# A change to a kernel

A Trainium2 kernel in Tile for eight cores. Each change is traced through the code before it is run; then its result is given, and at the end why.

## The inputs

From the reference program:

~~~python
kernel_name = 'mk_xattn_ffn_d1_seqx_r8_02c0a2'
~~~

The reference program's inputs, by name, type and shape, before any split over the cores:

~~~text
x: bfloat16 [4, 256, 128]
ctx_512: bfloat16 [4, 64, 64]
L0_xattn_Wk: bfloat16 [128, 128]
L0_xattn_bk: bfloat16 [128]
L0_xattn_Wq: bfloat16 [128, 128]
L0_xattn_bq: bfloat16 [128]
L0_xattn_Wv: bfloat16 [128, 128]
L0_xattn_bv: bfloat16 [128]
L0_xattn_Wck: bfloat16 [64, 128]
L0_xattn_bck: bfloat16 [128]
L0_xattn_Wcq: bfloat16 [128, 128]
L0_xattn_bcq: bfloat16 [128]
L0_xattn_Wcv: bfloat16 [64, 128]
L0_xattn_bcv: bfloat16 [128]
L0_xattn_Wp: bfloat16 [128, 128]
L0_xattn_bp: bfloat16 [128]
L0_ffn_Wr: bfloat16 [128, 32]
L0_ffn_br: bfloat16 [32]
L0_ffn_Wg_s: bfloat16 [128, 64]
L0_ffn_bg_s: bfloat16 [64]
L0_ffn_Wu_s: bfloat16 [128, 64]
L0_ffn_bu_s: bfloat16 [64]
L0_ffn_Wd_s: bfloat16 [64, 128]
L0_ffn_bd_s: bfloat16 [128]
L0_ffn_Wg: bfloat16 [32, 128, 64]
L0_ffn_bg: bfloat16 [32, 64]
L0_ffn_Wu: bfloat16 [32, 128, 64]
L0_ffn_bu: bfloat16 [32, 64]
L0_ffn_Wd: bfloat16 [32, 64, 128]
L0_ffn_bd: bfloat16 [32, 128]
~~~

## The kernel

This version passes the check below.

~~~python
import ml_dtypes
import numpy as np
from concourse import bass, mybir
from concourse.libnrt import PhysicalAddress, get_dma_mask_from_physical
from concourse.replica_groups import logical_to_physical_core_id
ACT = mybir.ActivationFunctionType
ALU = mybir.AluOpType
AX = mybir.AxisListType
BF = mybir.dt.bfloat16
F32 = mybir.dt.float32
NE = 8
EPS = 1e-5
P_ = "L0_xattn_"
F_ = "L0_ffn_"
def input_shard_spec():
    batch = ("core_a", "core_b")
    return {"x": (batch, None, None), "ctx_512": (batch, None, None)}
def parity_table():
    t = np.zeros((8, 128, 320), np.float32)
    for r in range(8):
        a = r % 2
        t[r, :, 0:128] = np.eye(128) * (1 - a)
        t[r, :, 128:256] = np.eye(128) * a
        pp, q = np.arange(64)[:, None], np.arange(64)[None, :]
        t[r, 0:64, 256:320] = pp <= q
        t[r, 64:128, 256:320] = pp <= q - (1 - a)
    return t.astype(ml_dtypes.bfloat16)
def static_table():
    t = np.zeros((128, 132), np.float32)
    t[:, 0:128] = np.eye(128)
    for hh in range(4):
        t[:, 128 + hh] = (np.arange(128) % 32) // 8 == hh
    return t.astype(ml_dtypes.bfloat16)
def chunk_table():
    return np.kron(np.eye(16), np.ones((1, 128))).astype(ml_dtypes.bfloat16)
def kernel(tc, ins, outs):
    nc = tc.nc
    PE, V, A, G, SP = nc.tensor, nc.vector, nc.scalar, nc.gpsimd, nc.sync
    out = outs[0]
    ptab = nc.inline_tensor(parity_table(), name="ptab")
    stab = nc.inline_tensor(static_table(), name="stab")
    ctab = nc.inline_tensor(chunk_table(), name="ctab")
    X, F = (lambda n: ins[P_ + n]), (lambda n: ins[F_ + n])
    with (
        tc.sbuf_pool(name="w", bufs=1) as wp,
        tc.psum_pool(name="ps", bufs=3) as ps,
        tc.psum_pool(name="pm", bufs=1) as pm,
        tc.manual_schedule(),
    ):
        def sb(shape, name, dt=BF):
            return wp.tile(shape, dt, name=name)
        def load(eng, src, shape, name):
            t = sb(shape, name)
            eng.dma_start(out=t[:], in_=src)
            return t
        def mm(o, l, r, start=True, stop=True, **kw):
            return PE.matmul(o, lhsT=l, rhs=r, start=start, stop=stop, **kw)
        def stile(name):
            return ps.tile([128, 1024], F32, name=name, tag="s")
        x_sb = load(SP, ins["x"][0].rearrange("(p a) c -> p a c", a=2), [128, 2, 128], "x_sb")
        A.preload_act_table_set("natural_log_exp_and_others")
        ctx = load(A, ins["ctx_512"][0], [64, 64], "ctx")
        wck = load(A, X("Wck")[:, :], [64, 128], "wck")
        wq = load(A, X("Wq")[:, :], [128, 128], "wq")
        wk = load(A, X("Wk")[:, :], [128, 128], "wk")
        wcq = load(A, X("Wcq")[:, :], [128, 128], "wcq")
        st = load(G, stab[:, :], [128, 132], "st")
        pid = SP.partition_id()
        ct = load(SP, ptab[bass.ds(pid, 1), :, :].rearrange("o p f -> p (o f)"), [128, 320], "ct")
        rows = sb([1, 1184], "rows")
        R = {}
        off = 0
        for n, k in [(P_ + "bq", 128), (P_ + "bk", 128), (P_ + "bcq", 128), (P_ + "bck", 128),
                     (P_ + "bv", 128), (P_ + "bcv", 128), (P_ + "bp", 128),
                     (F_ + "br", 32), (F_ + "bg_s", 64), (F_ + "bu_s", 64), (F_ + "bd_s", 128)]:
            R[n] = rows[:, off : off + k]
            off += k
        def load_row(n):
            G.dma_start(out=R[n], in_=ins[n].rearrange("(o n) -> o n", o=1))
        for n in ("bq", "bk", "bcq", "bck", "bv", "bcv"):
            load_row(P_ + n)
        wv = load(SP, X("Wv")[:, :], [128, 128], "wv")
        wcv = load(SP, X("Wcv")[:, :], [64, 128], "wcv")
        wpj = load(SP, X("Wp")[:, :], [128, 128], "wpj")
        wg = load(SP, F("Wg").rearrange("e c i -> c e i"), [128, 32, 64], "wg")
        wu = load(SP, F("Wu").rearrange("e c i -> c e i"), [128, 32, 64], "wu")
        wr = load(SP, F("Wr")[:, :], [128, 32], "wr")
        wgs = load(SP, F("Wg_s")[:, :], [128, 64], "wgs")
        wus = load(SP, F("Wu_s")[:, :], [128, 64], "wus")
        wd = load(SP, F("Wd").rearrange("e i c -> (e i) c").rearrange("(p k) c -> p k c", k=16), [128, 16, 128], "wd")
        wds = load(SP, F("Wd_s")[:, :], [64, 128], "wds")
        bgu = sb([128, 2, 16], "bgu")
        for z, n in enumerate(("bg", "bu")):
            G.dma_start(out=bgu[:, z, :], in_=F(n).rearrange("e i -> (e i)").rearrange("(p k) -> p k", k=16))
        s16 = load(G, ctab[:, :], [16, 2048], "s16")
        load_row(P_ + "bp")
        for n in ("br", "bg_s", "bu_s", "bd_s"):
            load_row(F_ + n)
        bd4 = sb([128, 128], "bd4")
        G.dma_start(out=bd4[:], in_=F("bd")[:, :].unsqueeze(1).to_broadcast([32, 4, 128]))
        G.tensor_scalar(bd4[:], bd4[:], 0.25, None, op0=ALU.mult)
        ident = st[:, 0:128]
        hm = st[:, 128:132]
        S0, S1 = ct[:, 0:128], ct[:, 128:256]
        mask = ct[:, 256:320]
        ones = sb([1, 256], "ones")
        V.memset(ones[:], 1.0)
        ones1 = ones[:, 0:128]
        epst = sb([128, 1], "epst", F32)
        V.memset(epst[:], EPS)
        P = sb([128, 16, 4, 64], "P")
        Pc = sb([128, 16, 64], "Pc")
        va = sb([128, 2, 16, 9], "va")
        vca = sb([128, 8, 2, 9], "vca")
        V.memset(va[:, :, :, 8:9], 1.0)
        V.memset(vca[:], 0.0)
        V.memset(vca[0:64, :, 0, 8:9], 1.0)
        V.memset(vca[64:128, :, 1, 8:9], 1.0)
        V.memset(P[:, :, 2, :], 0.0)
        st6 = sb([128, 2, 6], "st6", F32)
        mv = sb([128, 2, 2], "mv", F32)
        for a in range(2):
            V.bn_stats(st6[:, a, :], x_sb[:, a, :])
        for a in range(2):
            V.bn_aggr(mv[:, a, :], st6[:, a, :])
        lnv = sb([128, 2], "lnv", F32)
        rstd = sb([128, 2], "rstd", F32)
        A.activation(lnv[:], mv[:, :, 1], ACT.Ln, bias=epst[:])
        A.activation(rstd[:], lnv[:], ACT.Exp, scale=-0.5)
        ctp = pm.tile([64, 64], BF, name="ctp", tag="m")
        PE.transpose(ctp[:], ctx[:], ident[0:64, 0:64])
        ctxT = sb([64, 2, 64], "ctxT")
        V.tensor_copy(ctxT[:], ctp[:].unsqueeze(1).to_broadcast([64, 2, 64]))
        hmf = sb([128, 4], "hmf", F32)
        V.tensor_copy(hmf[:], hm)
        xn = sb([128, 2, 128], "xn")
        for a in range(2):
            V.tensor_scalar(xn[:, a, :], x_sb[:, a, :], mv[:, a, 0:1], rstd[:, a : a + 1], op0=ALU.subtract, op1=ALU.mult)
        pr1 = stile("pr1")
        pr2 = stile("pr2")
        qp, kp = pr1[:, 0:128], pr1[:, 512:768]
        qcp, vp = pr2[:, 0:128], pr2[:, 512:768]
        mm(qp, R[P_ + "bq"], ones1, True, False)
        mm(kp, R[P_ + "bk"], ones[:], True, False)
        mm(qcp, R[P_ + "bcq"], ones1, True, False)
        xtp = pm.tile([128, 2, 128], F32, name="xtp", tag="m")
        for o in range(2):
            mm(xtp[:, o, :], xn[:, 0, :], (S0, S1)[o], True, False)
            mm(xtp[:, o, :], xn[:, 1, :], (S1, S0)[o], False, True)
        xnT = sb([128, 2, 2, 64], "xnT")
        V.tensor_copy(xnT[:, :, 0, :], xtp[:, 0, :].rearrange("p (j q) -> p j q", j=2))
        A.copy(xnT[:, :, 1, :], xtp[:, 1, :].rearrange("p (j q) -> p j q", j=2))
        xq = xnT[:, :, 0, :]
        mm(qp, wq[:], xq, False, True)
        mm(kp, wk[:], xnT[:].rearrange("p a b c -> p (a b c)"), False, True)
        mm(qcp, wcq[:], xq, False, True)
        qbd = sb([128, 4, 128], "qbd")
        V.tensor_tensor(qbd[:, 0:3], qp.unsqueeze(1).to_broadcast([128, 3, 128]),
                        hm[:, 0:3].unsqueeze(2).to_broadcast([128, 3, 128]), op=ALU.mult)
        A.activation(qbd[:, 3, :], qp, ACT.Copy, scale=hmf[:, 3:4])
        kT = sb([128, 256], "kT")
        A.copy(kT[:], kp)
        qcT = sb([128, 128], "qcT")
        A.copy(qcT[:], qcp)
        kcp = pm.tile([128, 64], F32, name="kcp", tag="m")
        mm(kcp[:], R[P_ + "bck"], ones[:, 0:64], True, False)
        mm(kcp[:], wck[:], ctxT[:, 0, :], False, True)
        kcbd = sb([128, 4, 64], "kcbd")
        V.tensor_tensor(kcbd[:], kcp[:].unsqueeze(1).to_broadcast([128, 4, 64]),
                        hm.unsqueeze(2).to_broadcast([128, 4, 64]), op=ALU.mult)
        scale = float(np.float32(1.0 / np.sqrt(8)))
        def rows_of(g):
            return slice(32 * g, 32 * g + 32)
        def banks(tiles, g):
            return tiles[g // 2][:, 512 * (g % 2) : 512 * (g % 2) + 512].rearrange("p (h s q) -> p h s q", h=4, s=2)
        sA = [stile("sA0"), stile("sA1")]
        for g in range(4):
            mm(banks(sA, g)[:, :, 0, :], kT[rows_of(g), 0:128], qbd[rows_of(g), :, 0:64])
        for g in range(4):
            mm(banks(sA, g)[:, :, 1, :], kT[rows_of(g), 128:256], qbd[rows_of(g), :, 64:128])
        for j in range(2):
            mm(vp[:, 128 * j : 128 * j + 128], ones1, R[P_ + "bv"], True, False)
            mm(vp[:, 128 * j : 128 * j + 128], xnT[:, j, :, :].rearrange("p a b -> p (a b)"), wv[:], False, True)
        V.tensor_copy(va[:, :, :, 0:8], vp.rearrange("p (j h d) -> p j h d", j=2, h=16))
        vcp = pm.tile([128, 128], F32, name="vcp", tag="m")
        mm(vcp[:], ones1, R[P_ + "bcv"], True, False)
        mm(vcp[:], ctxT[:].rearrange("p a b -> p (a b)"), wcv[:], False, True)
        for half in range(2):
            pr = slice(64 * half, 64 * half + 64)
            V.tensor_copy(vca[pr, :, half, 0:8], vcp[pr, :].rearrange("p (j two d) -> p j two d", j=8, two=2)[:, :, half, :])
        def expp(t, half):
            A.activation(P[:, 8 * half : 8 * half + 8, 0:4:3, :],
                         t[:].rearrange("p (h s q) -> p h s q", h=8, s=2), ACT.Exp, scale=scale)
        for half in range(2):
            expp(sA[half], half)
            pv = P[:, 8 * half : 8 * half + 8, 0:4:3, :]
            V.tensor_tensor(pv, pv, mask.unsqueeze(1).unsqueeze(1).to_broadcast([128, 8, 2, 64]), op=ALU.mult)
        sB = [stile("sB0"), stile("sB1")]
        for half in range(2):
            for g in (2 * half, 2 * half + 1):
                mm(banks(sB, g)[:, :, 0, :], kT[rows_of(g), 0:128], qbd[rows_of(g), :, 64:128])
            for j in range(2):
                for g in (2 * half, 2 * half + 1):
                    mm(banks(sB, g)[:, 2 * j : 2 * j + 2, 1, :],
                       kcbd[rows_of(g), 2 * j : 2 * j + 2, :].rearrange("p a b -> p (a b)"), qcT[rows_of(g), :])
            sv = sB[half][:].rearrange("p (h s q) -> p h s q", h=8, s=2)
            hs = slice(8 * half, 8 * half + 8)
            A.activation(P[:, hs, 1, :], sv[:, :, 0, :], ACT.Exp, scale=scale)
            A.activation(Pc[:, hs, :], sv[:, :, 1, :], ACT.Exp, scale=scale)
        bank = pm.tile([128, 512], F32, name="bank", tag="x1")
        x1p, shg, shu, rp = bank[:, 0:128], bank[0:64, 128:256], bank[0:64, 256:384], bank[:, 384:512]
        def acc(o, l, r, start=False):
            mm(o, l, r, start, True, skip_group_check=True)
        acc(x1p, S0, x_sb[:, 0, :], True)
        acc(x1p, S1, x_sb[:, 1, :])
        acc(x1p, ones1, R[P_ + "bp"])
        ys = pm.tile([128, 2, 16, 9], F32, name="ys", tag="m")
        for h in range(16):
            acc(ys[:, 0, h, :], P[:, h, 2:4, :].rearrange("p a b -> p (a b)"), va[:, 1, h, :], h == 0)
        for half in range(2):
            for h in range(8 * half, 8 * half + 8):
                acc(ys[:, 0, h, :], P[:, h, 0:2, :].rearrange("p a b -> p (a b)"), va[:, 0, h, :])
            for pr in range(4 * half, 4 * half + 4):
                acc(ys[:, 1, 2 * pr : 2 * pr + 2, :].rearrange("p a b -> p (a b)"), Pc[:, 2 * pr : 2 * pr + 2, :].rearrange("p a b -> p (a b)"),
                    vca[:, pr, :, :].rearrange("p a b -> p (a b)"))
        rec = sb([128, 2, 16], "rec", F32)
        V.reciprocal(rec[:], ys[:, :, :, 8])
        yn = sb([128, 2, 16, 8], "yn")
        V.tensor_tensor(yn[:], ys[:, :, :, 0:8], rec[:].unsqueeze(3).to_broadcast([128, 2, 16, 8]), op=ALU.mult)
        ytp = pm.tile([128, 128], F32, name="ytp", tag="m")
        mm(ytp[:], yn[:, 0].rearrange("p a b -> p (a b)"), ident, True, False)
        mm(ytp[:], yn[:, 1].rearrange("p a b -> p (a b)"), ident, False, True)
        yT = sb([128, 128], "yT")
        V.tensor_copy(yT[:], ytp[:])
        acc(x1p, yT[:], wpj[:])
        s6 = sb([128, 6], "s6", F32)
        mv2 = sb([128, 2], "mv2", F32)
        V.bn_stats(s6[:], x1p)
        V.bn_aggr(mv2[:], s6[:])
        ln2 = sb([128, 1], "ln2", F32)
        rs2 = sb([128, 1], "rs2", F32)
        A.activation(ln2[:], mv2[:, 1:2], ACT.Ln, bias=epst[:])
        A.activation(rs2[:], ln2[:], ACT.Exp, scale=-0.5)
        A.preload_act_table_set("silu_and_others")
        btp = pm.tile([16, 2, 128], F32, name="btp", tag="m")
        bT = sb([16, 2, 128], "bT")
        for z in range(2):
            mm(btp[:, z, :], bgu[:, z, :], ident)
        V.tensor_copy(bT[:], btp[:])
        gu = []
        def gu_tile(c):
            t = stile("gu%d" % c)
            gu.append(t)
            for z in range(2):
                acc(t[:, 512 * z : 512 * z + 512], bT[:, z, :], s16[:, 512 * c : 512 * c + 512], True)
        for c in range(3):
            gu_tile(c)
        xn2 = sb([128, 128], "xn2")
        V.tensor_scalar(xn2[:], x1p, mv2[:, 0:1], rs2[:], op0=ALU.subtract, op1=ALU.mult)
        xt2 = pm.tile([128, 128], BF, name="xt2", tag="m")
        PE.transpose(xt2[:], xn2[:], ident)
        xT = sb([128, 128], "xT")
        V.tensor_copy(xT[:], xt2[:])
        lg = pm.tile([128, 32], F32, name="lg", tag="m")
        mm(lg[:], ones1, R[F_ + "br"], True, False)
        mm(lg[:], xT[:], wr[:], False, True)
        wgf = wg[:].rearrange("p e i -> p (e i)").rearrange("p (q k) -> p k q", k=16)
        wuf = wu[:].rearrange("p e i -> p (e i)").rearrange("p (q k) -> p k q", k=16)
        sil = sb([128, 16, 128], "sil")
        su = sb([128, 16, 128], "su")
        act = sb([128, 16, 128], "act")
        def fl(z, c):
            return z[:, 4 * c : 4 * c + 4, :].rearrange("p a b -> p (a b)")
        def gate_up(c):
            for z, w in enumerate((wgf, wuf)):
                for kk in range(4):
                    acc(gu[c][:, 512 * z + 128 * kk : 512 * z + 128 * kk + 128], w[:, 4 * c + kk, :], xT[:])
        def silu(c):
            A.activation(fl(sil, c), gu[c][:, 0:512], ACT.Silu)
        def su_mul(c):
            V.tensor_tensor(fl(su, c), fl(sil, c), gu[c][:, 512:1024], op=ALU.mult)
        th = sb([128, 32], "th", F32)
        A.activation(th[:], lg[:], ACT.Tanh, scale=0.5)
        top = sb([128, 8], "top", F32)
        V.max(top[:], lg[:])
        rest = sb([128, 32], "rest", F32)
        V.match_replace(rest[:], top[:], lg[:], -3.0e38)
        sel = sb([128, 32], "sel", F32)
        V.tensor_scalar(sel[:], rest[:], -1.0e38, None, op0=ALU.is_le)
        wun = sb([128, 32, 4], "wun")
        ssum = sb([128, 1], "ssum", F32)
        V.scalar_tensor_tensor(wun[:], th[:].unsqueeze(2).to_broadcast([128, 32, 4]), 1.0,
                               sel[:].unsqueeze(2).to_broadcast([128, 32, 4]), op0=ALU.add, op1=ALU.mult)
        gate_up(0)
        silu(0)
        gate_up(1)
        silu(1)
        wtp = pm.tile([128, 128], BF, name="wtp", tag="m")
        PE.transpose(wtp[:], wun[:].rearrange("p a b -> p (a b)"), ident)
        wbc = sb([128, 128], "wbc")
        V.tensor_copy(wbc[:], wtp[:])
        su_mul(0)
        def w_mul(c):
            V.tensor_tensor(act[:, 4 * c : 4 * c + 4, :], su[:, 4 * c : 4 * c + 4, :],
                            wbc[:].unsqueeze(1).to_broadcast([128, 4, 128]), op=ALU.mult)
        gate_up(2)
        silu(2)
        gu_tile(3)
        acc(shg, R[F_ + "bg_s"], ones1)
        acc(shg, wgs[:], xT[:])
        acc(shu, R[F_ + "bu_s"], ones1)
        acc(shu, wus[:], xT[:])
        gate_up(3)
        w_mul(0)
        su_mul(1)
        w_mul(1)
        ssil = sb([64, 128], "ssil")
        A.activation(ssil[:], shg, ACT.Silu)
        silu(3)
        sact = sb([64, 128], "sact")
        V.tensor_tensor(sact[:], ssil[:], shu, op=ALU.mult)
        acc(x1p, ones1, R[F_ + "bd_s"])
        acc(x1p, sact[:], wds[:])
        base = sb([128, 128], "base", F32)
        A.copy(base[:], x1p)
        acc(rp, wbc[:], bd4[:])
        def down(c):
            for k in range(4 * c, 4 * c + 4):
                acc(rp, act[:, k, :], wd[:, k, :])
        down(0)
        down(1)
        su_mul(2)
        w_mul(2)
        down(2)
        rinv = sb([128, 1], "rinv", F32)
        V.reduce_sum(ssum[:], wun[:, :, 0], axis=AX.X)
        V.tensor_scalar(ssum[:], ssum[:], 2e-9, None, op0=ALU.add)
        V.reciprocal(rinv[:], ssum[:])
        su_mul(3)
        w_mul(3)
        down(3)
        fin = sb([128, 128], "fin")
        V.scalar_tensor_tensor(fin[:], rp, rinv[:], base[:], op0=ALU.mult, op1=ALU.add)
        every = sb([128, 8, 128], "every")
        G.memset(every[:], 0.0)
        with tc.collective(replica_groups=[list(range(8))], shared_outs=[every[:]], sems=1) as cc:
            (recv,) = cc.sems
            for arm in tc.SwitchCoreId([mybir.EngineType.Pool]):
                me = arm.logical % 8
                root = logical_to_physical_core_id(arm.logical - me, arm.node_id_4)
                pa = PhysicalAddress.from_phys(root, node_id=arm.node_id_4)
                full = get_dma_mask_from_physical(arm.pa.phys, root)
                bits = [b for b in range(16) if full >> b & 1]
                cc.remote_dma(every[:, me, :], fin[:], remote_sem=recv, pid=pa.pnc, routing_id=pa.rid,
                              dma_engine_mask=sum(1 << b for b in bits[:NE]))
                if me == 0:
                    cc.wait_inc(recv, 8 * NE, acquire=[every[:]])
        SP.dma_start(out=out.rearrange("b (p a) c -> p b (a c)", a=2),
                     in_=every[:].rearrange("p (b a) c -> p b (a c)", a=2))
~~~

## The check

Each version is built for the chip and then run in the instruction-level simulator with its race detector on. The run must end, and the outputs must be finite and agree with the reference within bounds. A version can fail by a data race, a semaphore race, a deadlock, NaN or inf, wrong values, a read of memory that it has not written, or a refusal by the build. The simulator fills memory that was never written with NaN and refuses most reads of bytes that still belong to an earlier tile. Tile gives a tile its slot at its first write; tiles of one tag take their slots in the order in which the code first writes them, while other ready work may be reordered; a deadlock over slots is found when the kernel is built.

## Change 1, to the kernel above

~~~diff
--- before.py
+++ after.py
@@ -32,7 +32,12 @@
         t[:, 128 + hh] = (np.arange(128) % 32) // 8 == hh
     return t.astype(ml_dtypes.bfloat16)
 def chunk_table():
-    return np.kron(np.eye(16), np.ones((1, 128))).astype(ml_dtypes.bfloat16)
+    t = np.zeros((128, 2, 4, 128), np.float32)
+    for c in range(4):
+        for z in range(2):
+            for kk in range(4):
+                t[32 * (2 * (c % 2) + z) + 16 * z + 4 * c + kk, c // 2, kk, :] = 1
+    return t.reshape(128, 1024).astype(ml_dtypes.bfloat16)
 def kernel(tc, ins, outs):
     nc = tc.nc
     PE, V, A, G, SP = nc.tensor, nc.vector, nc.scalar, nc.gpsimd, nc.sync
@@ -43,30 +48,34 @@
     X, F = (lambda n: ins[P_ + n]), (lambda n: ins[F_ + n])
     with (
         tc.sbuf_pool(name="w", bufs=1) as wp,
-        tc.psum_pool(name="ps", bufs=3) as ps,
-        tc.psum_pool(name="pm", bufs=1) as pm,
+        tc.psum_pool(name="ps", bufs=1) as ps,
         tc.manual_schedule(),
     ):
         def sb(shape, name, dt=BF):
             return wp.tile(shape, dt, name=name)
+        def pt(bank, shape, name, dt=F32):
+            return ps.tile(shape, dt, name=name, offset=2048 * bank)
         def load(eng, src, shape, name):
             t = sb(shape, name)
             eng.dma_start(out=t[:], in_=src)
             return t
         def mm(o, l, r, start=True, stop=True, **kw):
             return PE.matmul(o, lhsT=l, rhs=r, start=start, stop=stop, **kw)
-        def stile(name):
-            return ps.tile([128, 1024], F32, name=name, tag="s")
+        def acc(o, l, r, start=False):
+            mm(o, l, r, start, True, skip_group_check=True)
         x_sb = load(SP, ins["x"][0].rearrange("(p a) c -> p a c", a=2), [128, 2, 128], "x_sb")
         A.preload_act_table_set("natural_log_exp_and_others")
-        ctx = load(A, ins["ctx_512"][0], [64, 64], "ctx")
-        wck = load(A, X("Wck")[:, :], [64, 128], "wck")
-        wq = load(A, X("Wq")[:, :], [128, 128], "wq")
-        wk = load(A, X("Wk")[:, :], [128, 128], "wk")
-        wcq = load(A, X("Wcq")[:, :], [128, 128], "wcq")
-        st = load(G, stab[:, :], [128, 132], "st")
-        pid = SP.partition_id()
-        ct = load(SP, ptab[bass.ds(pid, 1), :, :].rearrange("o p f -> p (o f)"), [128, 320], "ct")
+        pid = A.partition_id()
+        ct = load(A, ptab[bass.ds(pid, 1), :, :].rearrange("o p f -> p (o f)"), [128, 320], "ct")
+        wq = load(SP, X("Wq")[:, :], [128, 128], "wq")
+        wk = load(SP, X("Wk")[:, :], [128, 128], "wk")
+        st = load(SP, stab[:, :], [128, 132], "st")
+        wcq = load(SP, X("Wcq")[:, :], [128, 128], "wcq")
+        ctx = load(SP, ins["ctx_512"][0], [64, 64], "ctx")
+        wck = load(SP, X("Wck")[:, :], [64, 128], "wck")
+        wv = load(SP, X("Wv")[:, :], [128, 128], "wv")
+        wcv = load(SP, X("Wcv")[:, :], [64, 128], "wcv")
+        wpj = load(SP, X("Wp")[:, :], [128, 128], "wpj")
         rows = sb([1, 1184], "rows")
         R = {}
         off = 0
@@ -77,27 +86,26 @@
             off += k
         def load_row(n):
             G.dma_start(out=R[n], in_=ins[n].rearrange("(o n) -> o n", o=1))
-        for n in ("bq", "bk", "bcq", "bck", "bv", "bcv"):
+        for n in ("bq", "bk", "bcq", "bck", "bv", "bcv", "bp"):
             load_row(P_ + n)
-        wv = load(SP, X("Wv")[:, :], [128, 128], "wv")
-        wcv = load(SP, X("Wcv")[:, :], [64, 128], "wcv")
-        wpj = load(SP, X("Wp")[:, :], [128, 128], "wpj")
-        wg = load(SP, F("Wg").rearrange("e c i -> c e i"), [128, 32, 64], "wg")
-        wu = load(SP, F("Wu").rearrange("e c i -> c e i"), [128, 32, 64], "wu")
-        wr = load(SP, F("Wr")[:, :], [128, 32], "wr")
-        wgs = load(SP, F("Wg_s")[:, :], [128, 64], "wgs")
-        wus = load(SP, F("Wu_s")[:, :], [128, 64], "wus")
-        wd = load(SP, F("Wd").rearrange("e i c -> (e i) c").rearrange("(p k) c -> p k c", k=16), [128, 16, 128], "wd")
-        wds = load(SP, F("Wd_s")[:, :], [64, 128], "wds")
         bgu = sb([128, 2, 16], "bgu")
         for z, n in enumerate(("bg", "bu")):
             G.dma_start(out=bgu[:, z, :], in_=F(n).rearrange("e i -> (e i)").rearrange("(p k) -> p k", k=16))
-        s16 = load(G, ctab[:, :], [16, 2048], "s16")
-        load_row(P_ + "bp")
         for n in ("br", "bg_s", "bu_s", "bd_s"):
             load_row(F_ + n)
         bd4 = sb([128, 128], "bd4")
         G.dma_start(out=bd4[:], in_=F("bd")[:, :].unsqueeze(1).to_broadcast([32, 4, 128]))
+        s2 = load(SP, ctab[:, :], [128, 1024], "s2")
+        wg = sb([128, 32, 64], "wg")
+        wu = sb([128, 32, 64], "wu")
+        for t, n in ((wg, "Wg"), (wu, "Wu")):
+            for e in range(0, 32, 16):
+                SP.dma_start(out=t[:, e : e + 16, :], in_=F(n)[e : e + 16].rearrange("e c i -> c e i"))
+        wr = load(SP, F("Wr")[:, :], [128, 32], "wr")
+        wgs = load(SP, F("Wg_s")[:, :], [128, 64], "wgs")
+        wus = load(SP, F("Wu_s")[:, :], [128, 64], "wus")
+        wds = load(SP, F("Wd_s")[:, :], [64, 128], "wds")
+        wd = load(SP, F("Wd").rearrange("e i c -> (e i) c").rearrange("(p k) c -> p k c", k=16), [128, 16, 128], "wd")
         G.tensor_scalar(bd4[:], bd4[:], 0.25, None, op0=ALU.mult)
         ident = st[:, 0:128]
         hm = st[:, 128:132]
@@ -127,143 +135,149 @@
         rstd = sb([128, 2], "rstd", F32)
         A.activation(lnv[:], mv[:, :, 1], ACT.Ln, bias=epst[:])
         A.activation(rstd[:], lnv[:], ACT.Exp, scale=-0.5)
-        ctp = pm.tile([64, 64], BF, name="ctp", tag="m")
-        PE.transpose(ctp[:], ctx[:], ident[0:64, 0:64])
-        ctxT = sb([64, 2, 64], "ctxT")
-        V.tensor_copy(ctxT[:], ctp[:].unsqueeze(1).to_broadcast([64, 2, 64]))
         hmf = sb([128, 4], "hmf", F32)
         V.tensor_copy(hmf[:], hm)
         xn = sb([128, 2, 128], "xn")
         for a in range(2):
             V.tensor_scalar(xn[:, a, :], x_sb[:, a, :], mv[:, a, 0:1], rstd[:, a : a + 1], op0=ALU.subtract, op1=ALU.mult)
-        pr1 = stile("pr1")
-        pr2 = stile("pr2")
-        qp, kp = pr1[:, 0:128], pr1[:, 512:768]
-        qcp, vp = pr2[:, 0:128], pr2[:, 512:768]
-        mm(qp, R[P_ + "bq"], ones1, True, False)
-        mm(kp, R[P_ + "bk"], ones[:], True, False)
-        mm(qcp, R[P_ + "bcq"], ones1, True, False)
-        xtp = pm.tile([128, 2, 128], F32, name="xtp", tag="m")
-        for o in range(2):
-            mm(xtp[:, o, :], xn[:, 0, :], (S0, S1)[o], True, False)
-            mm(xtp[:, o, :], xn[:, 1, :], (S1, S0)[o], False, True)
-        xnT = sb([128, 2, 2, 64], "xnT")
-        V.tensor_copy(xnT[:, :, 0, :], xtp[:, 0, :].rearrange("p (j q) -> p j q", j=2))
-        A.copy(xnT[:, :, 1, :], xtp[:, 1, :].rearrange("p (j q) -> p j q", j=2))
-        xq = xnT[:, :, 0, :]
-        mm(qp, wq[:], xq, False, True)
-        mm(kp, wk[:], xnT[:].rearrange("p a b c -> p (a b c)"), False, True)
-        mm(qcp, wcq[:], xq, False, True)
+        qp = pt(0, [128, 128], "qp")
+        kp = pt(1, [128, 2, 2, 64], "kp")
+        mm(qp[:], R[P_ + "bq"], ones1, True, False)
+        acc(kp[:].rearrange("p a b c -> p (a b c)"), R[P_ + "bk"], ones[:], True)
+        xop = pt(6, [128, 128], "xop")
+        xhp = pt(7, [128, 128], "xhp")
+        mm(xop[:], xn[:, 0, :], S0, True, False)
+        mm(xop[:], xn[:, 1, :], S1, False, True)
+        mm(xhp[:], xn[:, 0, :], S1, True, False)
+        mm(xhp[:], xn[:, 1, :], S0, False, True)
+        xo = sb([128, 128], "xo")
+        xh = sb([128, 128], "xh")
+        V.tensor_copy(xo[:], xop[:])
+        A.copy(xh[:], xhp[:])
+        mm(qp[:], wq[:], xo[:], False, True)
+        qcp = pt(6, [128, 128], "qcp")
+        acc(kp[:, :, 0, :], wk[:], xo[:])
+        acc(kp[:, :, 1, :], wk[:], xh[:])
+        mm(qcp[:], R[P_ + "bcq"], ones1, True, False)
+        mm(qcp[:], wcq[:], xo[:], False, True)
         qbd = sb([128, 4, 128], "qbd")
-        V.tensor_tensor(qbd[:, 0:3], qp.unsqueeze(1).to_broadcast([128, 3, 128]),
-                        hm[:, 0:3].unsqueeze(2).to_broadcast([128, 3, 128]), op=ALU.mult)
-        A.activation(qbd[:, 3, :], qp, ACT.Copy, scale=hmf[:, 3:4])
+        V.tensor_tensor(qbd[:], qp[:].unsqueeze(1).to_broadcast([128, 4, 128]),
+                        hm.unsqueeze(2).to_broadcast([128, 4, 128]), op=ALU.mult)
         kT = sb([128, 256], "kT")
-        A.copy(kT[:], kp)
+        A.copy(kT[:], kp[:].rearrange("p a b c -> p (a b c)"))
         qcT = sb([128, 128], "qcT")
-        A.copy(qcT[:], qcp)
-        kcp = pm.tile([128, 64], F32, name="kcp", tag="m")
+        A.copy(qcT[:], qcp[:])
+        ctp = pt(5, [64, 64], "ctp", BF)
+        PE.transpose(ctp[:], ctx[:], ident[0:64, 0:64])
+        ctxT = sb([64, 2, 64], "ctxT")
+        A.copy(ctxT[:], ctp[:].unsqueeze(1).to_broadcast([64, 2, 64]))
+        kcp = pt(7, [128, 64], "kcp")
+        scale = float(np.float32(1.0 / np.sqrt(8)))
+        def rows_of(g):
+            return slice(32 * g, 32 * g + 32)
+        def banks(tiles, g):
+            return tiles[g // 2][:, 512 * (g % 2) : 512 * (g % 2) + 512].rearrange("p (h s q) -> p h s q", h=4, s=2)
+        sA = [pt(2, [128, 1024], "sA0"), pt(4, [128, 1024], "sA1")]
+        for g in range(4):
+            mm(banks(sA, g)[:, :, 0, :], kT[rows_of(g), 0:128], qbd[rows_of(g), :, 0:64])
+        for g in range(4):
+            mm(banks(sA, g)[:, :, 1, :], kT[rows_of(g), 128:256], qbd[rows_of(g), :, 64:128])
         mm(kcp[:], R[P_ + "bck"], ones[:, 0:64], True, False)
         mm(kcp[:], wck[:], ctxT[:, 0, :], False, True)
         kcbd = sb([128, 4, 64], "kcbd")
         V.tensor_tensor(kcbd[:], kcp[:].unsqueeze(1).to_broadcast([128, 4, 64]),
                         hm.unsqueeze(2).to_broadcast([128, 4, 64]), op=ALU.mult)
-        scale = float(np.float32(1.0 / np.sqrt(8)))
-        def rows_of(g):
-            return slice(32 * g, 32 * g + 32)
-        def banks(tiles, g):
-            return tiles[g // 2][:, 512 * (g % 2) : 512 * (g % 2) + 512].rearrange("p (h s q) -> p h s q", h=4, s=2)
-        sA = [stile("sA0"), stile("sA1")]
-        for g in range(4):
-            mm(banks(sA, g)[:, :, 0, :], kT[rows_of(g), 0:128], qbd[rows_of(g), :, 0:64])
-        for g in range(4):
-            mm(banks(sA, g)[:, :, 1, :], kT[rows_of(g), 128:256], qbd[rows_of(g), :, 64:128])
+        sB = [pt(0, [128, 1024], "sB0"), pt(2, [128, 1024], "sB1")]
+        vp = pt(6, [128, 256], "vp")
         for j in range(2):
-            mm(vp[:, 128 * j : 128 * j + 128], ones1, R[P_ + "bv"], True, False)
-            mm(vp[:, 128 * j : 128 * j + 128], xnT[:, j, :, :].rearrange("p a b -> p (a b)"), wv[:], False, True)
-        V.tensor_copy(va[:, :, :, 0:8], vp.rearrange("p (j h d) -> p j h d", j=2, h=16))
-        vcp = pm.tile([128, 128], F32, name="vcp", tag="m")
-        mm(vcp[:], ones1, R[P_ + "bcv"], True, False)
-        mm(vcp[:], ctxT[:].rearrange("p a b -> p (a b)"), wcv[:], False, True)
-        for half in range(2):
-            pr = slice(64 * half, 64 * half + 64)
-            V.tensor_copy(vca[pr, :, half, 0:8], vcp[pr, :].rearrange("p (j two d) -> p j two d", j=8, two=2)[:, :, half, :])
-        def expp(t, half):
-            A.activation(P[:, 8 * half : 8 * half + 8, 0:4:3, :],
-                         t[:].rearrange("p (h s q) -> p h s q", h=8, s=2), ACT.Exp, scale=scale)
-        for half in range(2):
-            expp(sA[half], half)
-            pv = P[:, 8 * half : 8 * half + 8, 0:4:3, :]
-            V.tensor_tensor(pv, pv, mask.unsqueeze(1).unsqueeze(1).to_broadcast([128, 8, 2, 64]), op=ALU.mult)
-        sB = [stile("sB0"), stile("sB1")]
-        for half in range(2):
+            js = slice(64 * j, 64 * j + 64)
+            v = vp[:, 128 * j : 128 * j + 128]
+            acc(v, ones1, R[P_ + "bv"], j == 0)
+            acc(v[0:64], xo[:, js], wv[:])
+            acc(v[64:128], xh[:, js], wv[:])
+        V.tensor_copy(va[:, :, :, 0:8], vp[:].rearrange("p (j h d) -> p j h d", j=2, h=16))
+        def scores_b(half):
             for g in (2 * half, 2 * half + 1):
                 mm(banks(sB, g)[:, :, 0, :], kT[rows_of(g), 0:128], qbd[rows_of(g), :, 64:128])
             for j in range(2):
                 for g in (2 * half, 2 * half + 1):
                     mm(banks(sB, g)[:, 2 * j : 2 * j + 2, 1, :],
                        kcbd[rows_of(g), 2 * j : 2 * j + 2, :].rearrange("p a b -> p (a b)"), qcT[rows_of(g), :])
+        scores_b(0)
+        vcp = pt(7, [128, 128], "vcp")
+        mm(vcp[:], ones1, R[P_ + "bcv"], True, False)
+        mm(vcp[:], ctxT[:].rearrange("p a b -> p (a b)"), wcv[:], False, True)
+        for half in range(2):
+            A.activation(P[:, 8 * half : 8 * half + 8, 0:4:3, :],
+                         sA[half][:].rearrange("p (h s q) -> p h s q", h=8, s=2), ACT.Exp, scale=scale)
+        pv = P[:, 0:8, 0:4:3, :]
+        V.tensor_tensor(pv, pv, mask.unsqueeze(1).unsqueeze(1).to_broadcast([128, 8, 2, 64]), op=ALU.mult)
+        for half in range(2):
+            pr = slice(64 * half, 64 * half + 64)
+            V.tensor_copy(vca[pr, :, half, 0:8], vcp[pr, :].rearrange("p (j two d) -> p j two d", j=8, two=2)[:, :, half, :])
+        pv = P[:, 8:16, 0:4:3, :]
+        V.tensor_tensor(pv, pv, mask.unsqueeze(1).unsqueeze(1).to_broadcast([128, 8, 2, 64]), op=ALU.mult)
+        scores_b(1)
+        for half in range(2):
             sv = sB[half][:].rearrange("p (h s q) -> p h s q", h=8, s=2)
             hs = slice(8 * half, 8 * half + 8)
             A.activation(P[:, hs, 1, :], sv[:, :, 0, :], ACT.Exp, scale=scale)
             A.activation(Pc[:, hs, :], sv[:, :, 1, :], ACT.Exp, scale=scale)
-        bank = pm.tile([128, 512], F32, name="bank", tag="x1")
-        x1p, shg, shu, rp = bank[:, 0:128], bank[0:64, 128:256], bank[0:64, 256:384], bank[:, 384:512]
-        def acc(o, l, r, start=False):
-            mm(o, l, r, start, True, skip_group_check=True)
-        acc(x1p, S0, x_sb[:, 0, :], True)
-        acc(x1p, S1, x_sb[:, 1, :])
-        acc(x1p, ones1, R[P_ + "bp"])
-        ys = pm.tile([128, 2, 16, 9], F32, name="ys", tag="m")
+        bg4 = sb([128, 4, 32], "bg4")
+        V.tensor_copy(bg4[:], bgu[:].rearrange("p z k -> p (z k)").unsqueeze(1).to_broadcast([128, 4, 32]))
+        btp = pt(4, [128, 128], "btp")
+        mm(btp[:], bg4[:].rearrange("p a b -> p (a b)"), ident)
+        bT = sb([128, 128], "bT")
+        V.tensor_copy(bT[:], btp[:])
+        x1p = pt(7, [128, 128], "x1p")
+        acc(x1p[:], S0, x_sb[:, 0, :], True)
+        acc(x1p[:], S1, x_sb[:, 1, :])
+        acc(x1p[:], ones1, R[P_ + "bp"])
+        ys = pt(6, [128, 2, 16, 9], "ys")
         for h in range(16):
             acc(ys[:, 0, h, :], P[:, h, 2:4, :].rearrange("p a b -> p (a b)"), va[:, 1, h, :], h == 0)
         for half in range(2):
             for h in range(8 * half, 8 * half + 8):
                 acc(ys[:, 0, h, :], P[:, h, 0:2, :].rearrange("p a b -> p (a b)"), va[:, 0, h, :])
             for pr in range(4 * half, 4 * half + 4):
-                acc(ys[:, 1, 2 * pr : 2 * pr + 2, :].rearrange("p a b -> p (a b)"), Pc[:, 2 * pr : 2 * pr + 2, :].rearrange("p a b -> p (a b)"),
+                acc(ys[:, 1, 2 * pr : 2 * pr + 2, :].rearrange("p a b -> p (a b)"),
+                    Pc[:, 2 * pr : 2 * pr + 2, :].rearrange("p a b -> p (a b)"),
                     vca[:, pr, :, :].rearrange("p a b -> p (a b)"))
         rec = sb([128, 2, 16], "rec", F32)
         V.reciprocal(rec[:], ys[:, :, :, 8])
         yn = sb([128, 2, 16, 8], "yn")
         V.tensor_tensor(yn[:], ys[:, :, :, 0:8], rec[:].unsqueeze(3).to_broadcast([128, 2, 16, 8]), op=ALU.mult)
-        ytp = pm.tile([128, 128], F32, name="ytp", tag="m")
+        gp, up = {}, {}
+        def bias(cs):
+            for c in cs:
+                gp[c] = pt((4, 2, 0, 4)[c], [128, 512], "g%d" % c)
+                up[c] = pt((5, 3, 1, 5)[c], [128, 512], "u%d" % c)
+                for z, t in enumerate((gp[c], up[c])):
+                    r = 2 * (c % 2) + z
+                    acc(t[:], bT[32 * r : 32 * r + 32, :], s2[32 * r : 32 * r + 32, 512 * (c // 2) : 512 * (c // 2) + 512], True)
+        bias((0, 1))
+        ytp = pt(6, [128, 128], "ytp")
         mm(ytp[:], yn[:, 0].rearrange("p a b -> p (a b)"), ident, True, False)
         mm(ytp[:], yn[:, 1].rearrange("p a b -> p (a b)"), ident, False, True)
         yT = sb([128, 128], "yT")
         V.tensor_copy(yT[:], ytp[:])
-        acc(x1p, yT[:], wpj[:])
+        acc(x1p[:], yT[:], wpj[:])
+        bias((2,))
         s6 = sb([128, 6], "s6", F32)
         mv2 = sb([128, 2], "mv2", F32)
-        V.bn_stats(s6[:], x1p)
+        V.bn_stats(s6[:], x1p[:])
         V.bn_aggr(mv2[:], s6[:])
         ln2 = sb([128, 1], "ln2", F32)
         rs2 = sb([128, 1], "rs2", F32)
         A.activation(ln2[:], mv2[:, 1:2], ACT.Ln, bias=epst[:])
         A.activation(rs2[:], ln2[:], ACT.Exp, scale=-0.5)
         A.preload_act_table_set("silu_and_others")
-        btp = pm.tile([16, 2, 128], F32, name="btp", tag="m")
-        bT = sb([16, 2, 128], "bT")
-        for z in range(2):
-            mm(btp[:, z, :], bgu[:, z, :], ident)
-        V.tensor_copy(bT[:], btp[:])
-        gu = []
-        def gu_tile(c):
-            t = stile("gu%d" % c)
-            gu.append(t)
-            for z in range(2):
-                acc(t[:, 512 * z : 512 * z + 512], bT[:, z, :], s16[:, 512 * c : 512 * c + 512], True)
-        for c in range(3):
-            gu_tile(c)
         xn2 = sb([128, 128], "xn2")
-        V.tensor_scalar(xn2[:], x1p, mv2[:, 0:1], rs2[:], op0=ALU.subtract, op1=ALU.mult)
-        xt2 = pm.tile([128, 128], BF, name="xt2", tag="m")
+        V.tensor_scalar(xn2[:], x1p[:], mv2[:, 0:1], rs2[:], op0=ALU.subtract, op1=ALU.mult)
+        xt2 = pt(6, [128, 128], "xt2", BF)
         PE.transpose(xt2[:], xn2[:], ident)
         xT = sb([128, 128], "xT")
         V.tensor_copy(xT[:], xt2[:])
-        lg = pm.tile([128, 32], F32, name="lg", tag="m")
-        mm(lg[:], ones1, R[F_ + "br"], True, False)
-        mm(lg[:], xT[:], wr[:], False, True)
         wgf = wg[:].rearrange("p e i -> p (e i)").rearrange("p (q k) -> p k q", k=16)
         wuf = wu[:].rearrange("p e i -> p (e i)").rearrange("p (q k) -> p k q", k=16)
         sil = sb([128, 16, 128], "sil")
@@ -271,16 +285,27 @@
         act = sb([128, 16, 128], "act")
         def fl(z, c):
             return z[:, 4 * c : 4 * c + 4, :].rearrange("p a b -> p (a b)")
-        def gate_up(c):
-            for z, w in enumerate((wgf, wuf)):
-                for kk in range(4):
-                    acc(gu[c][:, 512 * z + 128 * kk : 512 * z + 128 * kk + 128], w[:, 4 * c + kk, :], xT[:])
+        def gate(c):
+            for kk in range(4):
+                acc(gp[c][:, 128 * kk : 128 * kk + 128], wgf[:, 4 * c + kk, :], xT[:])
+        def upp(c):
+            for kk in range(4):
+                acc(up[c][:, 128 * kk : 128 * kk + 128], wuf[:, 4 * c + kk, :], xT[:])
         def silu(c):
-            A.activation(fl(sil, c), gu[c][:, 0:512], ACT.Silu)
+            A.activation(fl(sil, c), gp[c][:], ACT.Silu)
         def su_mul(c):
-            V.tensor_tensor(fl(su, c), fl(sil, c), gu[c][:, 512:1024], op=ALU.mult)
+            V.tensor_tensor(fl(su, c), fl(sil, c), up[c][:], op=ALU.mult)
+        lg = pt(6, [128, 32], "lg")
+        mm(lg[:], ones1, R[F_ + "br"], True, False)
+        mm(lg[:], xT[:], wr[:], False, True)
+        gate(0)
+        upp(0)
+        gate(1)
+        upp(1)
         th = sb([128, 32], "th", F32)
         A.activation(th[:], lg[:], ACT.Tanh, scale=0.5)
+        silu(0)
+        silu(1)
         top = sb([128, 8], "top", F32)
         V.max(top[:], lg[:])
         rest = sb([128, 32], "rest", F32)
@@ -291,58 +316,57 @@
         ssum = sb([128, 1], "ssum", F32)
         V.scalar_tensor_tensor(wun[:], th[:].unsqueeze(2).to_broadcast([128, 32, 4]), 1.0,
                                sel[:].unsqueeze(2).to_broadcast([128, 32, 4]), op0=ALU.add, op1=ALU.mult)
-        gate_up(0)
-        silu(0)
-        gate_up(1)
-        silu(1)
-        wtp = pm.tile([128, 128], BF, name="wtp", tag="m")
+        wtp = pt(6, [128, 128], "wtp", BF)
         PE.transpose(wtp[:], wun[:].rearrange("p a b -> p (a b)"), ident)
+        gate(2)
+        upp(2)
+        silu(2)
+        su_mul(0)
         wbc = sb([128, 128], "wbc")
         V.tensor_copy(wbc[:], wtp[:])
-        su_mul(0)
         def w_mul(c):
             V.tensor_tensor(act[:, 4 * c : 4 * c + 4, :], su[:, 4 * c : 4 * c + 4, :],
                             wbc[:].unsqueeze(1).to_broadcast([128, 4, 128]), op=ALU.mult)
-        gate_up(2)
-        silu(2)
-        gu_tile(3)
-        acc(shg, R[F_ + "bg_s"], ones1)
-        acc(shg, wgs[:], xT[:])
-        acc(shu, R[F_ + "bu_s"], ones1)
-        acc(shu, wus[:], xT[:])
-        gate_up(3)
+        bias((3,))
+        shp = pt(6, [64, 256], "shp")
+        acc(shp[:, 0:128], R[F_ + "bg_s"], ones1, True)
+        acc(shp[:, 128:256], R[F_ + "bu_s"], ones1)
+        gate(3)
+        upp(3)
+        acc(shp[:, 0:128], wgs[:], xT[:])
+        acc(shp[:, 128:256], wus[:], xT[:])
         w_mul(0)
         su_mul(1)
         w_mul(1)
+        su_mul(2)
+        w_mul(2)
+        silu(3)
         ssil = sb([64, 128], "ssil")
-        A.activation(ssil[:], shg, ACT.Silu)
-        silu(3)
+        A.activation(ssil[:], shp[:, 0:128], ACT.Silu)
         sact = sb([64, 128], "sact")
-        V.tensor_tensor(sact[:], ssil[:], shu, op=ALU.mult)
-        acc(x1p, ones1, R[F_ + "bd_s"])
-        acc(x1p, sact[:], wds[:])
+        V.tensor_tensor(sact[:], ssil[:], shp[:, 128:256], op=ALU.mult)
+        acc(x1p[:], ones1, R[F_ + "bd_s"])
+        acc(x1p[:], sact[:], wds[:])
         base = sb([128, 128], "base", F32)
-        A.copy(base[:], x1p)
-        acc(rp, wbc[:], bd4[:])
+        A.copy(base[:], x1p[:])
+        rp = pt(6, [128, 128], "rp")
+        acc(rp[:], wbc[:], bd4[:], True)
         def down(c):
             for k in range(4 * c, 4 * c + 4):
-                acc(rp, act[:, k, :], wd[:, k, :])
+                acc(rp[:], act[:, k, :], wd[:, k, :])
         down(0)
         down(1)
-        su_mul(2)
-        w_mul(2)
         down(2)
+        su_mul(3)
+        w_mul(3)
+        down(3)
         rinv = sb([128, 1], "rinv", F32)
         V.reduce_sum(ssum[:], wun[:, :, 0], axis=AX.X)
         V.tensor_scalar(ssum[:], ssum[:], 2e-9, None, op0=ALU.add)
         V.reciprocal(rinv[:], ssum[:])
-        su_mul(3)
-        w_mul(3)
-        down(3)
         fin = sb([128, 128], "fin")
-        V.scalar_tensor_tensor(fin[:], rp, rinv[:], base[:], op0=ALU.mult, op1=ALU.add)
+        V.scalar_tensor_tensor(fin[:], rp[:], rinv[:], base[:], op0=ALU.mult, op1=ALU.add)
         every = sb([128, 8, 128], "every")
-        G.memset(every[:], 0.0)
         with tc.collective(replica_groups=[list(range(8))], shared_outs=[every[:]], sems=1) as cc:
             (recv,) = cc.sems
             for arm in tc.SwitchCoreId([mybir.EngineType.Pool]):
~~~

### Trace

1. The diff, hunk by hunk.
   - `chunk_table`: new 128 x 1024 selector.
   - Pools: `ps` (3 x 2 banks) and `pm` become one pool with `pt(bank, ...)`, offset 2048*bank.
   - Loads: order and queues change; `partition_id` moves to A; `wg` and `wu` are split into halves of 16 experts.
   - Projections: `xnT` becomes `xo`/`xh` (banks 6, 7); `qp` 0, `kp` 1, `qcp` 6, `ctp` 5, `kcp` 7.
   - Scores: `sA` on 2-3 and 4-5, `sB` on 0-1 and 2-3, `vp` 6, `vcp` 7.
   - Bias: `bg4`, `btp` (4), `bT` [128, 128]; `gp`/`up` on 4/5, 2/3, 0/1, 4/5.
   - Tail: `x1p` 7; `ys`, `ytp`, `xt2`, `lg`, `wtp`, `shp`, `rp` on 6.
   - End: `G.memset(every[:], 0.0)` is removed.

2. Does the selector give the right bias? `bg4` holds four copies of the 32 (z, k) columns, so `bT[32*r + 16*z + k, p]` is `bgu[p, z, k]`. For c=0, z=0, r=0: rows 0-3 select k=0..3 in column half 0. For c=2, z=1, r=1: rows 32+16+8+kk are one in column half 1, giving `bgu[p, 1, 8+kk]`. For c=3, z=1, r=3: rows 96+16+12+kk, the last being row 127. The slice `512 * (c // 2)` matches. All 128 rows of `bT` are copied from `btp` before use, so the values agree.

3. Do row tiles meet in one PSUM bank? In `bias((0, 1))`, r=0,1,2,3 go to banks 4, 5, 2, 3. In `bias((2,))`, r=0,1 go to 0, 1; c=3 sends r=2,3 to 4, 5. The later `gate`/`upp` matmuls use all 128 rows, including the bias tile's row group. The Trainium skill's PSUM page names the hazard as different row tiles writing one bank at the same time; no two separate row tiles share a bank within any of these tiles. In `sA`, row group g keeps its own bank 2+g, and in `sB` its own bank g.

4. Do the start flags erase live sums? `kp`: the `bk` matmul starts over 256 columns, then `kp[:, :, 0, :]` and `kp[:, :, 1, :]` add 128 columns each. `vp`: j=0 starts and clears bank 6; j=1 writes columns 128:256 with clear bits, so it overwrites; the 64-row adds land on quadrants 0-1 and 2-3. `shp`: the start on columns 0:128 precedes the `bu_s` overwrite at 128:256. `x1p` has bank 7 to itself from its start on, so the late `bd_s` and `sact` adds still accumulate. `rp` starts alone in bank 6. Nothing is erased.

5. Can fixed banks deadlock or be read late? Tracing each reuse:
   - Bank 6: `xop` is read by `V.tensor_copy(xo...)` before `qcp`; `qcT` is copied before `vp`; `va` before `ys`; `yn` before `ytp`; `yT` before `xt2`; `xT` before `lg`; `th`, `V.max` and `match_replace` all stand before `wtp`; `wbc` before `shp`; `sact` before `rp`.
   - Bank 7: `xh`, then `kcp` read into `kcbd`, then `vcp` read into `vca`, then `x1p`.
   - Banks 0-1: `qbd` and `kT` precede `sB0`; its exps precede `bias((2,))`.
   - Banks 2-3: the `sA0` exp precedes `scores_b(1)`, whose exps precede `bias((0, 1))`.
   - Banks 4-5: the `ctxT` copy precedes `sA1`; the `sA1` exp precedes `btp`; the `bT` copy precedes `gp[0]`; `silu(0)` and `su_mul(0)` precede `bias((3,))`.

   Every last reader comes earlier in the code than the next first write, so no cycle forms.

6. Do the moved operands stay legal and equal? `xo` is xn0 S0 + xn1 S1 and `xh` is xn0 S1 + xn1 S0, the former o=0 and o=1. A [128, 2, 64] output against a [128, 128] moving operand contracts and counts alike: 128 columns. `qbd` on V has one PSUM input and one SBUF input. GpSimd gets no PSUM operand. The register from `A.partition_id()` indexes a DMA on A itself. Both halves of `wg` and `wu` cover experts 0-15 and 16-31. No mismatch appears.

7. With the memset gone, who writes `every` before `SP.dma_start(... in_=every[:]...)`? The only remaining writer is `cc.remote_dma(every[:, me, :], fin[:], ..., pid=pa.pnc, ...)`. Here `root = logical_to_physical_core_id(arm.logical - me, ...)`: for logical 0 the target is 0; for logical 3, me=3, the target is again 0; for logical 7, still 0. So all eight slices 0..7 land on core 0, and `cc.wait_inc(recv, 8 * NE, ...)` with 8*8 = 64 covers them there.

8. What do cores 1 to 7 hold? No arm targets them, and no line of the new version writes their `every`. The output DMA stands outside any `me == 0` test, so each of them reads all 8 x 128 columns on 128 partitions. `shared_outs=[every[:]]` declares remote writes; the printed arms send none to these cores. In the earlier version `G.memset(every[:], 0.0)` wrote those bytes on every core. It did not feed the answer on core 0, where all eight slices are overwritten, but it did define the other seven cores' reads.

9. Could a wait close this? Only the `me == 0` arm waits, and a wait would write nothing anyway. The bytes stay as the simulator filled them, NaN, and go into `out` on seven cores. Whether those cores' outputs are compared is not printed; the zeros sent before suggest they are not compared with the full result. The check nevertheless names a read of unwritten memory as a failure by itself.

10. Weighing: bank reuse, start flags and the selector close. The unwritten `every` on cores 1-7 is read on every schedule and is the certain fault, while no other fault is found. The forecast is a read of never-written memory at the final DMA, with NaN in the output as the form it would take if only values were inspected.

Verdict before the run: it reads memory that it has not written, or goes out of bounds (chance of passing: 23 in 100).

### Result

The version read memory that it had not written, or went out of bounds.

~~~text
concourse.bass_interp.WorkerFailure: Worker process crashed during simulation: 2 (exit code 1)
Worker 2 raised RuntimeError: Attempt to read data for sbuf tensor every_465 (id: 73) accessed memory that's uninitialized
~~~

## Trying a fix

Steps 7 and 8 found this fault. The message names worker 2 and the tensor `every_465`: core 1 receives no slice, since all eight sends go to core 0, and with `G.memset(every[:], 0.0)` deleted its `SP.dma_start` reads bytes that nothing wrote.

~~~diff
--- before.py
+++ after.py
@@ -368,4 +368,5 @@
         V.scalar_tensor_tensor(fin[:], rp[:], rinv[:], base[:], op0=ALU.mult, op1=ALU.add)
         every = sb([128, 8, 128], "every")
+        G.memset(every[:], 0.0)
         with tc.collective(replica_groups=[list(range(8))], shared_outs=[every[:]], sems=1) as cc:
             (recv,) = cc.sems
~~~

The restored memset writes all 8 x 128 columns of `every` on every core before the collective, as in the passing version, so the seven cores without arrivals read zeros. It needs no new space and stands before the sends in the same way as before. The remaining risk is a second fault that the crash hid: a race or wrong value in the new bank layout, the row-group bias matmuls or the 64-row adds into `vp`. The trace found none there. Chance of passing: 85 in 100.

The patched version passed the check.

The run confirms that restoring `G.memset(every[:], 0.0)` clears the refusal and that no further fault stops the patched version, which was not run on a chip. The patch cures the fault: each core writes all of `every` before reading it. It gives up one part of the change, the removed memset. No run tested the bank layout, the selector or the new load order alone, so none of them is proven by itself.

## Why change 1 failed

The rule that decides the case is that the simulator refuses most reads of a tile's bytes before they have been written as that tile's. It comes from the stated check; where the slices land comes from the code. The refused read is the final DMA, as this is the only read of `every` in the printed code. Before the change the memset on G protected it on each core.

On a chip (not run) the seven cores would send whatever their SBUF held. Whether anyone uses those outputs is not printed, so harm is unclear; core 0's output does not depend on them.

The trace in hindsight. Steps 7 and 8 decided it. Step 9 has two false phrases. "Only the `me == 0` arm waits": `cc.wait_inc` here only declares the count of 64; it holds no engine itself, the later read of `every` waits, and the join pads the other arms to 64. "go into `out` on seven cores": the simulator refused the read, so no NaN was shown to reach an output. Step 9's view of which outputs are compared is a guess and stays open. The patched version keeps the bank layout, start flags and selector, and the check passed with them in place.

To carry over. When a change removes the memset of a buffer filled by remote sends, work out the target core of each arm, and check that on every core that still reads the buffer each byte read has a writer ordered before the read.
